# A change to a kernel

A Trainium2 kernel in raw Bass. Each change is traced through the code before it is run; then its result is given, and at the end why.

## The inputs

From the reference program:

~~~python
kernel_name = 'mk_adaln_attn_ffn_d1_seqx_r8_4dcc5e'
~~~

The reference program's inputs, by name, type and shape:

~~~text
x: float32 [2, 512, 128]
cond_1024: float32 [2, 128]
L0_cond_Wx: float32 [128, 512]
L0_cond_Wh: float32 [128, 512]
L0_cond_b: float32 [512]
L0_attn_W_qkv: float32 [128, 384]
L0_attn_b_qkv: float32 [384]
L0_attn_ln_w: float32 [128]
L0_attn_ln_b: float32 [128]
L0_cond2_W_z: float32 [128, 128]
L0_cond2_U_z: float32 [128, 128]
L0_cond2_C_z: float32 [128, 128]
L0_cond2_b_z: float32 [128]
L0_cond2_W_r: float32 [128, 128]
L0_cond2_U_r: float32 [128, 128]
L0_cond2_C_r: float32 [128, 128]
L0_cond2_b_r: float32 [128]
L0_cond2_W: float32 [128, 128]
L0_cond2_U: float32 [128, 128]
L0_cond2_C: float32 [128, 128]
L0_cond2_b: float32 [128]
L0_ffn_gate: float32 [128, 8]
L0_ffn_W1: float32 [8, 128, 256]
L0_ffn_b1: float32 [8, 256]
L0_ffn_W2: float32 [8, 256, 128]
L0_ffn_b2: float32 [8, 128]
~~~

## The kernel

This version passes the check below. Parts that the changes do not touch are left out, as marked.

~~~python
from contextlib import ExitStack
import concourse.bass as bass
from concourse import mybir
F32 = mybir.dt.float32
BF16 = mybir.dt.bfloat16
FP16 = mybir.dt.float16
ALU = mybir.AluOpType
ACT = mybir.ActivationFunctionType
AX = mybir.AxisListType
D = 128
SPAN = 32
LN_EPS = 1e-5
NE, HID = 8, 256
EULER = 2.718281828459045
HSCALE = 4096.0
GRID = 1.5 * 2.0 ** 24
PARTS_W, PARTS_H = 3, 2
PROD_FIRST = [(2, 0), (1, 0), (0, 0)]
PROD_SECOND = [(1, 1), (0, 1)]
PROD_X = [(2, 0), (1, 1), (0, 2), (1, 0), (0, 1), (0, 0)]
def adaln_kernel(nc: bass.Bass, t_in, out: bass.AP):
    B, T, _ = t_in["x"].shape
    C = SPAN
    NCH = T // C
    SEG = 2 * C
    NSEG = T // SEG
    LAG = 12
    FIRST = C + LAG
    R = C * B
    TOK = T * B
    NT = TOK // 128
    TILE = 128 // B
    KH = HID // 128
    HALF = 512
    assert TILE == SEG and KH == 2
    LH = 0
    GH = LH + 4 * D
    QKV = GH + 3 * D
    NSTATE = QKV + 3 * D
    LX = NSTATE
    GX = LX + 4 * D
    NW = GX + 3 * D
    SCORE_SCALE = 1.0 / float(D * SPAN) ** 0.5
    with ExitStack() as ctx:
        def sb(name, shape, dt=F32):
            return ctx.enter_context(nc.sbuf_tensor(name, shape, dt))
        def pb(name, shape=(128, 512)):
            return ctx.enter_context(nc.psum_tensor(name, list(shape), F32))
        def sem(name):
            return ctx.enter_context(nc.semaphore(name))
        wall = sb("wall", [128, NW])
        wrest = sb("wrest", [128, NW])
        wparts = sb("wparts", [128, PARTS_W, NW], BF16)
        cw = sb("cw", [128, 3 * D])
        condT = sb("condT", [128, B])
        xrows = sb("xrows", [R, NCH, D])
        xrest = sb("xrest", [128, TOK])
        xTparts = sb("xTparts", [128, 3, TOK + R], BF16)
        xchunk = sb("xchunk", [128, 3, R], BF16)
        ident = sb("ident", [128, 128])
        lnw = sb("lnw", [R, D])
        lnb = sb("lnb", [R, D])
        bqk = sb("bqk", [128, 2])
        bv = sb("bv", [2 * R, D])
        bias_in = sb("bias_in", [B, 7 * D])
        bias_sum = sb("bias_sum", [B, 7 * D])
        bias_rest = sb("bias_rest", [B, 7 * D])
        bias_p = sb("bias_p", [B, 7 * D], BF16)
        bias_rows = sb("bias_rows", [128, 7 * D], BF16)
        onehot = sb("onehot", [128, C, B], BF16)
        batch_rows = sb("batch_rows", [B, C * 2, B])
        mask = sb("mask", [128, R])
        neghalf = sb("neghalf", [R, 1])
        lstm_h = [sb(f"lstm_h{p}", [128, SEG + 1, B, 3], FP16) for p in range(PARTS_H)]
        l_gates = sb("l_gates", [128, 3, B, 3])
        l_g = sb("l_g", [128, B, 3])
# ... lines 77 to 82 left out
        wneg = sb("wneg", [128, 2, 2 * D], BF16)
# ... lines 84 to 131 left out
        def lstm_pre(c, g):
            return g_pre[c] if g == 3 else ifo_pre[c][:, :, g, :]
        zc_pre = [p[:, 0:2 * R].rearrange("p (t g b) -> p t g b", g=2, b=B) for p in p_zc]
        xT_bank = [p_a, p_b]
        p_vz, p_same = p_rg[1], p_zc[1]
        def expert_banks(last):
            return (p_lstm[0], p_lstm[1]) if last else (p_a, p_b)
        tail_banks = p_lstm + p_rg
        tail_out_banks = p_zc
        lstm_w_in = sem("lstm_w_in")
        rest_w_in = sem("rest_w_in")
        cond_in = sem("cond_in")
        small_in = sem("small_in")
        SMALL = 8
        x_in = sem("x_in")
        ffn_in = sem("ffn_in")
        x2_saved = sem("x2_saved")
        stored = sem("stored")
        pool_step = sem("pool_step")
        dve_step = sem("dve_step")
        ident_ready = sem("ident_ready")
        batch_rows_ready = sem("batch_rows_ready")
        consts_ready = sem("consts_ready")
        same_pre = sem("same_pre")
        mask_same = sem("mask_same")
        mask_ready = sem("mask_ready")
        xT_pre = sem("xT_pre")
        xT_ready = sem("xT_ready")
        vz_pre = sem("vz_pre")
        first_pre = sem("first_pre")
        bias_ready = sem("bias_ready")
        lstm_w_ready = sem("lstm_w_ready")
        rest_w_ready = sem("rest_w_ready")
        seg_sems = []
        def seg_sem(name):
            seg_sems.append(sem(name))
            return seg_sems[-1]
        lstm_h1_ready = seg_sem("lstm_h1_ready")
        lstm_h2_ready = seg_sem("lstm_h2_ready")
# ... lines 171 to 231 left out
        tail_gT_pre = sem("tail_gT_pre")
        tail_gT_ready = sem("tail_gT_ready")
        tail_hid_pre = sem("tail_hid_pre")
        tail_hid_ready = sem("tail_hid_ready")
        tail_eo_pre = sem("tail_eo_pre")
        tail_acc_ready = sem("tail_acc_ready")
        block = ctx.enter_context(nc.Block())
        def w(part, col):
            return wparts[:, part, col:col + D]
        def seg_end(eng, n):
            eng.drain().then_inc(seg_done, 1)
            eng.wait_ge(seg_go, n + 1)
            eng.sem_inc(seg_entered, 1)
        def lstm_place(i):
            return i // C, i % C
        def gru_place(i):
            t = i - C - LAG + SEG
            return t // C % 2, t % C
        def before(i):
            return i if i else SEG
        def attentions(first, last):
            return [(C, 0)] if first else [(0, -1)] if last else [(0, -1), (C, 0)]
        def gru_steps(first, last):
            return range(FIRST, SEG) if first else range(C + LAG) if last else range(SEG)
        def expert_work(first, last):
            if first:
                return {}
            work = [("gates", 0, 0), ("bias", 0, 0)]
            for e in range(NE):
                work += [("hidden", e, j) for j in range(KH)] + [("out", e, j) for j in range(KH)]
            if last:
                steps = range(1, C + LAG)
            else:
                steps = list(range(LAG, C)) + [C + LAG] + list(range(C + LAG + 2, SEG))
            return dict(zip(steps, work))
        LOGITS = C + LAG + 1
        GATE_STEPS = {i: j for j, i in enumerate([LOGITS + 1, LOGITS + 2, LOGITS + 3] + list(range(LOGITS + 5, LOGITS + 16)))}
        @block.sync
        def _(sp):
            def load(dst, src, s):
                sp.dma_start(dst, src).then_inc(s, 16)
            load(wall[:, LX:LX + 4 * D], t_in["L0_cond_Wx"], lstm_w_in)
            load(wall[:, LH:LH + 4 * D], t_in["L0_cond_Wh"], lstm_w_in)
            load(wall[:, QKV:QKV + 3 * D], t_in["L0_attn_W_qkv"], rest_w_in)
            for g, n in enumerate(("L0_cond2_U_r", "L0_cond2_U_z", "L0_cond2_U")):
                load(wall[:, GH + g * D:GH + (g + 1) * D], t_in[n], rest_w_in)
            for g, n in enumerate(("L0_cond2_W_r", "L0_cond2_W_z", "L0_cond2_W")):
                load(wall[:, GX + g * D:GX + (g + 1) * D], t_in[n], rest_w_in)
            load(gate_w[:, :], t_in["L0_ffn_gate"], ffn_in)
            load(w1[:, :, :], t_in["L0_ffn_W1"].rearrange("e d h -> d e h"), ffn_in)
            load(w2[:, :, :, :], t_in["L0_ffn_W2"].rearrange("e (k p) d -> p e k d", p=128), ffn_in)
            sp.dma_start(b1[:, :, :], t_in["L0_ffn_b1"].rearrange("e (k p) -> p e k", p=128),
                         allow_slow_non_contiguous=True).then_inc(ffn_in, 16)
            load(b2[:, :], t_in["L0_ffn_b2"], ffn_in)
            def end_segment(n):
                sp.wait_ge(seg_done, 4 * (n + 1))
                sp.sem_inc(seg_clearing, 1)
                sp.sem_clear(range(seg_sems[0].num, seg_sems[-1].num + 1))
                sp.drain().then_inc(seg_go, 1)
            def save_x2(n, first, last):
                for k, (_, c) in enumerate(attentions(first, last)):
                    sp.wait_ge(x2_ready, k + 1)
                    half = c % 2 * R
                    sp.dma_start(x2all[half:half + R, bass.ds(n + 1 + c, 1), :].rearrange("r n d -> r (n d)"),
                                 x2rows[:, :]).then_inc(x2_saved, 16)
            def slot(n):
                return x2all[:, bass.ds(n - 1, 1), :].rearrange("r n d -> r (n d)")
            save_x2(0, True, False)
            end_segment(0)
            with sp.Fori(1, NSEG) as n:
                sp.wait_ge(x2_saved, 16 * (2 * n - 1))
                sp.dma_start(acc[:, :], slot(n)).then_inc(acc_in, 16)
                save_x2(n, False, False)
                sp.wait_ge(acc_ready, NE + 1)
                sp.dma_start(slot(n), acc[:, :]).then_inc(acc_saved, 16)
                sp.wait_ge(acc_saved, 16)
                end_segment(n)
            save_x2(NSEG, False, True)
            def store(lo, hi):
                for b in range(B):
                    sp.dma_start(out[b, lo * TILE:hi * TILE, :].rearrange("(k t) d -> t k d", t=TILE),
                                 x2all[b:128:B, lo + 1:hi + 1, :]).then_inc(stored, 16)
            store(0, NT - 2)
            sp.wait_ge(acc_ready, NE + 1)
            store(NT - 2, NT - 1)
            sp.wait_ge(tail_acc_ready, NE + 1)
            store(NT - 1, NT)
            sp.wait_ge(stored, 16 * 3 * B)
        @block.gpsimd
        def _(pool):
# ... lines 322 to 342 left out
            pool.memset(xTparts[:, :, TOK:], 0.0)
            pool.memset(gathered[:, :, :], 0.0)
            pool.memset(x2all[:, 0, :], 0.0)
            pool.memset(gates[:, :], 0.0)
            pool.memset(euler[:, :], EULER)
            pool.memset(l_gates[:, :, :, :], 0.0)
            pool.memset(l_c[:, :, :], 0.0)
            pool.memset(l_g[:, :, :], 0.0)
            pool.memset(g_mul[:, :, :], 0.0)
            pool.memset(g_add[:, :, :], 0.0).then_inc(pool_step, 1)
            pool.wait_ge(pool_step, 7)
            pool.memset(lstm_h[0][:, :, :, 0], -HSCALE)
            pool.memset(g_rh1[:, :, 1], -1.0)
            pool.memset(g_mul[:, :, 4:6], 1.0)
            pool.memset(g_add[:, :, 4], GRID)
            pool.memset(g_add[:, :, 5], -GRID)
            pool.memset(g_add[:, :, 1], HSCALE).then_inc(consts_ready, 1)
            pool.wait_ge(consts_ready, 1)
            pool.wait_ge(mask_same, 1)
            pool.affine_select(out=mask[0:R, :], in_=mask[0:R, :], compare_op=ALU.is_gt, fill=0.0, base=0,
                               pattern=[[-1, R]], channel_multiplier=1).then_inc(mask_ready, 1)
            pool.affine_select(out=mask[R:2 * R, :], in_=mask[R:2 * R, :], compare_op=ALU.is_ge, fill=0.0, base=0,
                               pattern=[[1, R]], channel_multiplier=-1).then_inc(mask_ready, 1)
            def segment(n, first, last):
                atts = attentions(first, last)
                def residual(k):
                    if k:
                        pool.wait_ge(x2_ready, k)
                    pool.tensor_tensor(xln[:, :], xrows[:, bass.ds(2 * n + atts[k][1], 1), :].rearrange("r n d -> r (n d)"),
                                       lnb[:, :], ALU.add).then_inc(xln_ready, 1)
                    pool.wait_ge(xln_ready, k + 1)
                def next_inputs(k):
                    if k:
                        pool.wait_ge(lstm_in_used, k)
                    pool.tensor_copy(xchunk[:, :, :], xTparts[:, :, bass.ds((2 * n + 1 + k) * R, R)]).then_inc(xchunk_ready, 1)
                def inv_std(k):
                    pool.wait_ge(var_ready, k + 1)
                    pool.tensor_tensor(rstd[:, :], var_eps[:, :], neghalf[:, :], ALU.pow).then_inc(rstd_ready, 1)
                    pool.wait_ge(rstd_ready, k + 1)
                def gather(lo, hi, step):
                    pool.tensor_copy(gathered[:, step:step + hi - lo, :], gru_hf[:, lo + 1:hi + 1, :, 3]).then_inc(gathering, 1)
                if not first:
                    pool.tensor_copy(tile_h[:, :], gathered[:, :, :].rearrange("p t b -> p (t b)")).then_inc(tile_moved, 1)
                    pool.wait_ge(tile_moved, 1)
                    gather(FIRST, SEG, 0)
                if not last:
                    next_inputs(0)
                residual(0)
                if first:
                    next_inputs(1)
                inv_std(0)
                if not first and not last:
                    next_inputs(1)
                if not first:
                    pool.wait_ge(gru_hf_ready, C)
                    gather(0, C, SEG - FIRST)
                    if not last:
                        residual(1)
                        inv_std(1)
                    pool.wait_ge(gru_hf_ready, C + LAG)
                    gather(C, C + LAG, SEG - LAG)
                if not first and not last:
                    pool.wait_ge(gate_step, 3)
                    pool.tensor_tensor(exps[:, :], euler[:, :], expo[:, :], ALU.pow).then_inc(exps_ready, 1)
                if not last:
                    seg_end(pool, n)
            pool.wait_ge(x_in, 16 * B)
            pool.wait_ge(small_in, 16 * SMALL)
            pool.wait_ge(xT_ready, 1)
            pool.wait_ge(mask_ready, 2)
            pool.wait_ge(first_pre, 1)
            segment(0, True, False)
            with pool.Fori(1, NSEG) as n:
                segment(n, False, False)
            segment(NSEG, False, True)
            pool.wait_ge(tail_gate_step, 3)
            pool.tensor_tensor(exps[:, :], euler[:, :], expo[:, :], ALU.pow).then_inc(tail_exps_ready, 1)
        @block.scalar
        def _(act):
            for b in range(B):
                act.dma_start(xrows[b:R:B, :, :], t_in["x"][b].rearrange("(n t) d -> t n d", t=C)).then_inc(x_in, 16)
            act.dma_start(condT[:, :], t_in["cond_1024"].rearrange("b d -> d b"),
                          allow_slow_non_contiguous=True).then_inc(cond_in, 16)
            for g, n in enumerate(("L0_cond2_C_r", "L0_cond2_C_z", "L0_cond2_C")):
                act.dma_start(cw[:, g * D:(g + 1) * D], t_in[n]).then_inc(cond_in, 16)
            n_small = 0
            def small(dst, src):
                act.dma_start(dst, src).then_inc(small_in, 16)
                return 1
            n_small += small(bias_in[:, 0:4 * D], t_in["L0_cond_b"].partition_broadcast(B))
            for g, n in enumerate(("L0_cond2_b_r", "L0_cond2_b_z", "L0_cond2_b")):
                n_small += small(bias_in[:, (4 + g) * D:(5 + g) * D], t_in[n].partition_broadcast(B))
            n_small += small(lnw[:, :], t_in["L0_attn_ln_w"].partition_broadcast(R))
            n_small += small(lnb[:, :], t_in["L0_attn_ln_b"].partition_broadcast(R))
            act.dma_start(bqk[:, :], t_in["L0_attn_b_qkv"][0:2 * D].rearrange("(k p) -> p k", p=128),
                          allow_slow_non_contiguous=True).then_inc(small_in, 16)
            n_small += 1
            n_small += small(bv[R:2 * R, :], t_in["L0_attn_b_qkv"][2 * D:3 * D].partition_broadcast(R))
            assert n_small == SMALL
            def query(k):
                act.wait_ge(q_pre_ready, k)
                act.activation(qT[:, :], p_a[:, 0:R], ACT.Identity, bias=bqk[:, 0:1]).then_inc(q_ready, 1)
            def move_keys(k):
                act.wait_ge(s_pre_ready, k)
                act.activation(kT[:, 0:R], kT[:, R:2 * R], ACT.Copy).then_inc(keys_moved, 1)
            def move_values(k):
                act.wait_ge(o_ready, k)
                act.activation(vrows[0:R, :], vrows[R:2 * R, :], ACT.Copy).then_inc(values_moved, 1)
            side = {1: query, 4: move_keys, 5: move_values}
            def relu(e, j, last):
                act.wait_ge(hid_pre, KH * e + j + 1)
                act.activation(hidden[:, j, :], expert_banks(last)[0][:, 0:128], ACT.Relu, bias=b1[:, e, j:j + 1],
                               scale=1.0 / HSCALE).then_inc(hid_ready, 1)
            def segment(n, first, last):
                steps = gru_steps(first, last)
                starts = [a for a, _ in attentions(first, last)]
                work = expert_work(first, last)
                for i in range(C + LAG if last else SEG):
                    for k, a in enumerate(starts):
                        if i - a in side:
                            side[i - a](k + 1)
                    what, e, j = work.get(i - 1, ("", 0, 0))
                    if what == "hidden":
                        relu(e, j, last)
                    if i in steps:
                        s = i - steps[0] + 1
                        c, t = gru_place(i)
                        act.wait_ge(gru_r_pre_ready, s)
                        act.activation(gru_hf[:, before(i), :, 2], r_pre[c][:, t, :], ACT.Sigmoid).then_inc(gru_r_ready, 1)
                        act.wait_ge(gru_z_pre_ready, s)
                        act.activation(g_zc[:, :], zc_pre[c][:, t, 0, :], ACT.Sigmoid, scale=-1.0).then_inc(gru_zc_ready, 1)
                        act.activation(g_mul[:, :, 2], zc_pre[c][:, t, 0, :], ACT.Sigmoid).then_inc(gru_z_ready, 1)
                    if not last:
                        c, t = lstm_place(i)
                        j = 3 * B * t
                        act.wait_ge(lstm_ifo_pre_ready, i + 1)
                        act.activation(l_gates[:, :, :, 0].rearrange("p g b -> p (g b)"), p_lstm[c][:, j:j + 3 * B], ACT.Sigmoid).then_inc(lstm_sig_ready, 1)
                        act.wait_ge(lstm_g_pre_ready, i + 1)
                        act.activation(l_g[:, :, 1], g_pre[c][:, t, :], ACT.Tanh).then_inc(lstm_g_ready, 1)
                    if i in steps:
                        c, t = gru_place(i)
                        act.wait_ge(gru_c_pre_ready, s)
                        act.activation(g_mul[:, :, 3], zc_pre[c][:, t, 1, :], ACT.Tanh).then_inc(gru_t_ready, 1)
                    if not last:
                        act.wait_ge(lstm_c_ready, i + 1)
                        act.activation(l_gates[:, 2, :, 1], l_c[:, :, 1], ACT.Tanh).then_inc(lstm_tc_ready, 1)
                if not last:
                    seg_end(act, n)
            act.wait_ge(consts_ready, 1)
            act.wait_ge(small_in, 16 * SMALL)
            segment(0, True, False)
            act.wait_ge(ffn_in, 16 * 5)
            with act.Fori(1, NSEG) as n:
                segment(n, False, False)
            segment(NSEG, False, True)
            for i in range(KH * NE):
                act.wait_ge(tail_hid_pre, i + 1)
                act.activation(tail_hidden[:, i // KH, i % KH, :], tail_banks[i % 4][:, 0:128], ACT.Relu,
                               bias=b1[:, i // KH, i % KH:i % KH + 1], scale=1.0 / HSCALE).then_inc(tail_hid_ready, 1)
        @block.vector
        def _(dve):
            def link(ins, n=[0]):
                n[0] += 1
                ins.then_inc(dve_step, 1)
                dve.wait_ge(dve_step, n[0])
            def split3(parts, src, rest, scale=None):
                if scale is None:
                    link(dve.tensor_copy(parts[0], src))
                    link(dve.tensor_tensor(rest, src, parts[0], ALU.subtract))
                else:
                    link(dve.tensor_scalar(parts[0], src, scale, None, ALU.mult))
                    link(dve.scalar_tensor_tensor(out=rest, in0=src, scalar=scale, in1=parts[0],
                                                  op0=ALU.mult, op1=ALU.subtract))
                link(dve.tensor_copy(parts[1], rest))
                return dve.tensor_tensor(parts[2], rest, parts[1], ALU.subtract)
            def split_w(lo, hi, scale=None):
                return split3([wparts[:, p, lo:hi] for p in range(3)], wall[:, lo:hi], wrest[:, lo:hi], scale)
            link(dve.memset(bias_rows[:, :], 0.0))
            link(dve.memset(top[:, :], -1.0))
            dve.wait_ge(lstm_w_in, 32)
            split_w(LX, LX + 4 * D).then_inc(lstm_w_ready, 1)
            for h in range(TOK // HALF):
                dve.wait_ge(xT_pre, (h + 1) * (HALF // R))
                ins = split3([xTparts[:, p, h * HALF:(h + 1) * HALF] for p in range(3)], xT_bank[h][:, :],
                             xrest[:, h * HALF:(h + 1) * HALF])
                link(ins)
            link(dve.tensor_copy(xchunk[:, :, :], xTparts[:, :, 0:R]))
            dve.sem_inc(xT_ready, 1)
            split_w(LH, LH + 4 * D, 1.0 / HSCALE).then_inc(lstm_w_ready, 1)
            dve.wait_ge(small_in, 16 * SMALL)
            dve.wait_ge(vz_pre, 1)
            link(dve.tensor_copy(bias_sum[:, 0:4 * D], bias_in[:, 0:4 * D]))
            link(dve.tensor_tensor(bias_sum[:, 4 * D:7 * D], p_vz[0:B, 0:3 * D], bias_in[:, 4 * D:7 * D], ALU.add))
            link(dve.tensor_copy(bias_p[:, :], bias_sum[:, :]))
            link(dve.tensor_copy(bias_rows[0:B, :], bias_p[:, :]))
            link(dve.tensor_tensor(bias_rest[:, :], bias_sum[:, :], bias_p[:, :], ALU.subtract))
            link(dve.tensor_copy(bias_p[:, :], bias_rest[:, :]))
            link(dve.tensor_copy(bias_rows[32:32 + B, :], bias_p[:, :]))
            dve.tensor_tensor(bias_rows[64:64 + B, :], bias_rest[:, :], bias_p[:, :], ALU.subtract).then_inc(bias_ready, 1)
            dve.wait_ge(same_pre, 1)
            dve.tensor_scalar(mask[:, :], p_same[:, 0:R], SCORE_SCALE, None, ALU.mult).then_inc(mask_same, 1)
            dve.wait_ge(rest_w_in, 16 * 7)
            link(split_w(GH, NSTATE, 1.0 / HSCALE))
            dve.tensor_scalar(wneg[:, :, :], wparts[:, 0:2, GH:GH + 2 * D], -1.0, None, ALU.mult)
            split_w(GX, NW).then_inc(rest_w_ready, 1)
            dve.wait_ge(consts_ready, 1)
            dve.wait_ge(mask_ready, 2)
            def scan(out_, mul, op, other):
                def flat(x):
                    return x.rearrange("p b k -> p (b k)")
                return dve.tensor_tensor_scan(flat(out_), flat(mul), flat(other), 0.0, ALU.mult, op)
            def gru_gates(i, s):
                was = gru_hf[:, before(i), :, :]
                dve.wait_ge(gru_r_ready, s)
                dve.tensor_tensor(g_rh1[:, :, 3], was[:, :, 2], was[:, :, 3], ALU.mult).then_inc(gru_rh1_ready, 1)
                dve.wait_ge(gru_rh1_ready, s)
                scan(g_rh2[:, :, :], was, ALU.subtract, g_rh1[:, :, :]).then_inc(gru_rh2_ready, 1)
                dve.wait_ge(gru_zc_ready, s)
                dve.tensor_tensor(g_add[:, :, 3], g_zc[:, :], was[:, :, 3], ALU.mult).then_inc(gru_kept_ready, 1)
            def gru_state(i, s, kept, last):
                if kept and i == FIRST:
# ... lines 564 to 566 left out
                if last:
                    dve.wait_ge(gru_kept_ready, s)
                scan(now, g_mul[:, :, :], ALU.add, g_add[:, :, :]).then_inc(gru_hf_ready, 1)
                scan(gru_h1[:, :, :], g_mul[:, :, :], ALU.add, g_add[:, :, :]).then_inc(gru_h1_ready, 1)
                dve.wait_ge(gru_hf_ready, s)
                dve.scalar_tensor_tensor(out=gru_h2[:, :], in0=now[:, :, 4], scalar=GRID, in1=now[:, :, 3],
                                         op0=ALU.subtract, op1=ALU.subtract).then_inc(gru_h2_ready, 1)
            def lstm_cell(i):
                dve.wait_ge(lstm_sig_ready, i + 1)
                dve.tensor_tensor(l_gates[:, 0, :, 1], l_gates[:, 1, :, 0], l_c[:, :, 1], ALU.mult).then_inc(lstm_fc_ready, 1)
                dve.wait_ge(lstm_fc_ready, i + 1)
                dve.wait_ge(lstm_g_ready, i + 1)
                scan(l_c[:, :, :], l_g[:, :, :], ALU.add, l_gates[:, 0, :, :]).then_inc(lstm_c_ready, 1)
            l_out = l_gates[:, :, :, :].rearrange("p g b k -> p (g b k)")[:, 2 * 3 * B - 1:3 * 3 * B - 1]
            def lstm_state(i):
                dve.wait_ge(lstm_tc_ready, i + 1)
                dve.scalar_tensor_tensor(out=lstm_h[0][:, i + 1, :, 2], in0=l_gates[:, 2, :, 0], scalar=HSCALE,
                                         in1=l_gates[:, 2, :, 1], op0=ALU.mult, op1=ALU.mult).then_inc(lstm_h1_ready, 1)
                dve.wait_ge(lstm_h1_ready, i + 1)
                dve.tensor_tensor_scan(lstm_h[1][:, i + 1, :, :].rearrange("p b k -> p (b k)"), l_out,
                                       lstm_h[0][:, i + 1, :, :].rearrange("p b k -> p (b k)"), 0.0,
                                       ALU.mult, ALU.subtract).then_inc(lstm_h2_ready, 1)
            def keys(k, saved):
                if k > 1:
                    dve.wait_ge(keys_moved, k - 1)
                dve.wait_ge(k_pre_ready, k)
                dve.tensor_scalar(kT[:, R:2 * R], p_b[:, 0:R], bqk[:, 1:2], None, ALU.add).then_inc(k_ready, 1)
            def values(k, saved):
                if k > 1:
                    dve.wait_ge(values_moved, k - 1)
                dve.wait_ge(v_pre_ready, k)
                dve.tensor_tensor(vrows[R:2 * R, :], p_a[R:2 * R, 0:D], bv[R:2 * R, :], ALU.add).then_inc(v_ready, 1)
            def masked_scores(k, saved):
                dve.wait_ge(s_pre_ready, k)
                dve.tensor_tensor(sT[:, :], p_b[:, 0:R], mask[:, :], ALU.mult).then_inc(s_ready, 1)
            def ln_stats(k, saved):
                dve.wait_ge(o_ready, k)
                dve.bn_stats(stats[:, :], p_b[0:R, 0:D]).then_inc(ln_step, 1)
            def ln_variance(k, saved):
                dve.wait_ge(ln_step, 3 * k - 2)
                dve.bn_aggr(aggr[:, :], stats[:, :]).then_inc(ln_step, 1)
# ... lines 608 to 620 left out
            def split_a(k, saved):
                dve.wait_ge(x2T_ready, k)
                dve.tensor_copy(x2parts[0][:, :], p_a[:, 0:R]).then_inc(x2p_ready, 1)
            def split_b(k, saved):
                dve.wait_ge(x2p_ready, 3 * k - 2)
                dve.tensor_tensor(x2rest[:, :], p_a[:, 0:R], x2parts[0][:, :], ALU.subtract).then_inc(x2_split, 1)
            def split_c(k, saved):
                dve.wait_ge(x2_split, k)
                dve.tensor_copy(x2parts[1][:, :], x2rest[:, :]).then_inc(x2p_ready, 1)
            def split_d(k, saved):
                dve.wait_ge(x2p_ready, 3 * k - 1)
                dve.tensor_tensor(x2parts[2][:, :], x2rest[:, :], x2parts[1][:, :], ALU.subtract).then_inc(x2p_ready, 1)
# ... lines 633 to 662 left out
            def expert_sums(what, e, j, last):
# ... lines 664 to 668 left out
                elif what == "bias":
                    dve.wait_ge(eo_pre, 1)
                    if last:
                        dve.wait_ge(x2_saved, 16 * (NCH - 1))
                    else:
                        dve.wait_ge(acc_in, 16)
                    dve.tensor_tensor(total, bank_e[:, 0:D], total, ALU.add).then_inc(acc_ready, 1)
                elif what == "out" and j == KH - 1:
                    dve.wait_ge(eo_pre, e + 2)
                    dve.wait_ge(acc_ready, e + 1)
                    dve.scalar_tensor_tensor(out=total, in0=bank_e[:, 0:D], scalar=gates[:, e:e + 1], in1=total,
                                             op0=ALU.mult, op1=ALU.add).then_inc(acc_ready, 1)
            def segment(n, first, last):
                steps = gru_steps(first, last)
                atts = attentions(first, last)
                kept = not first
                work = expert_work(first, last)
                for i in range(C + LAG if last else SEG):
                    for k, (a, c) in enumerate(atts):
                        for piece in side.get(i - a, []):
                            piece(k + 1, None if first else 16 * (2 * n + c))
                    if i - 1 in work:
                        expert_sums(*work[i - 1], last)
                    if not first and not last and i in GATE_STEPS:
                        next_gates(GATE_STEPS[i])
                    if i in steps:
                        gru_gates(i, i - steps[0] + 1)
                    if not last:
                        lstm_cell(i)
                    if i in steps:
                        gru_state(i, i - steps[0] + 1, kept, last)
                    if not last:
                        lstm_state(i)
                if not last:
                    seg_end(dve, n)
# ... lines 704 to 715 left out
            dve.tensor_copy(gates_T[:, :], p_a[0:NE, 0:128]).then_inc(tail_gT_ready, 1)
            dve.wait_ge(x2_saved, 16 * NCH)
            dve.wait_ge(tail_eo_pre, 1)
            last_tile = x2all[:, NT, :]
            dve.tensor_tensor(last_tile, p_b[:, 0:D], last_tile, ALU.add).then_inc(tail_acc_ready, 1)
            for e in range(NE):
                dve.wait_ge(tail_eo_pre, e + 2)
                dve.wait_ge(tail_acc_ready, e + 1)
                dve.scalar_tensor_tensor(out=last_tile, in0=tail_out_banks[e % 2][:, 0:D], scalar=gates[:, e:e + 1],
                                         in1=last_tile, op0=ALU.mult, op1=ALU.add).then_inc(tail_acc_ready, 1)
        @block.tensor
        def _(pe):
            def mm(out_, lhsT, rhs, start=False):
                return pe.matmul(out_, lhsT, rhs, start=start, stop=True, skip_group_check=True)
            def by_step(x):
                return x.rearrange("p (t b) -> p t b", b=B)
            def lstm_from_x(c, g):
                mm(lstm_pre(c, g), bias_rows[:, g * D:(g + 1) * D], onehot[:, :, :], start=(g in (3, 0)))
                for a, b in PROD_X:
                    ins = mm(lstm_pre(c, g), w(a, LX + g * D), by_step(xchunk[:, b, :]))
                return ins
            def gru_outs(c):
                return [r_pre[c], zc_pre[c][:, :, 0, :], zc_pre[c][:, :, 1, :]]
            pe.wait_ge(ident_ready, 1)
            pe.wait_ge(x_in, 16 * B)
            for n in range(NCH):
                h, j = n * R // HALF, n * R % HALF
                pe.transpose(xT_bank[h][:, j:j + R], xrows[:, n, :], ident[0:R, 0:R]).then_inc(xT_pre, 1)
            pe.wait_ge(cond_in, 16 * 4)
            mm(p_vz[0:B, 0:3 * D], condT[:, :], cw[:, :], start=True).then_inc(vz_pre, 1)
            pe.wait_ge(batch_rows_ready, 1)
            batches = batch_rows[:, :, :].rearrange("p t b -> p (t b)")
            mm(p_same[:, 0:R], batches, batches[:, 0:R], start=True).then_inc(same_pre, 1)
            pe.wait_ge(bias_ready, 1)
            pe.wait_ge(consts_ready, 1)
            pe.wait_ge(lstm_w_ready, 2)
            pe.wait_ge(xT_ready, 1)
            for g in (3, 0, 1, 2):
                lstm_from_x(0, g)
            for g in range(4):
                ins = mm(lstm_pre(0, g)[:, 0, :], wall[:, LH + g * D:LH + (g + 1) * D], condT[:, :])
            ins.then_inc(first_pre, 1)
            pe.wait_ge(rest_w_ready, 1)
            def lstm_products(i, gates, pairs):
                c, t = lstm_place(i)
                for g in gates:
                    for a, b in pairs:
                        ins = mm(lstm_pre(c, g)[:, t, :], w(a, LH + g * D), lstm_h[b][:, before(i), :, 2])
                return ins
# ... lines 765 to 772 left out
            def states(c):
                lo = 1 if c == 0 else 1 + C
                return [lstm_h[p][:, lo:lo + C, :, 2].rearrange("p t b -> p (t b)") for p in range(PARTS_H)]
            def queries_keys(k, c, last):
                if k == 2:
                    pe.wait_ge(hid_ready, sum(1 for i, x in expert_work(False, False).items() if i < C and x[0] == "hidden"))
                    pe.wait_ge(acc_ready, 1 + sum(1 for i, x in expert_work(False, False).items()
                                                  if i < C and x[0] == "out" and x[2] == KH - 1))
                for j, (out_, done) in enumerate(((p_a, q_pre_ready), (p_b, k_pre_ready))):
                    for m, (a, b) in enumerate(pairs):
                        ins = mm(out_[:, 0:R], w(a, QKV + j * D), states(c)[b], start=(m == 0))
                    ins.then_inc(done, 1)
            def values(k, c, last):
                pe.wait_ge(q_ready, k)
                for m, (a, b) in enumerate(pairs):
                    ins = mm(p_a[R:2 * R, 0:D], states(c)[b], w(a, QKV + 2 * D), start=(m == 0))
                ins.then_inc(v_pre_ready, 1)
            def scores(k, c, last):
                pe.wait_ge(k_ready, k)
                mm(p_b[:, 0:R], kT[:, :], qT[:, :], start=True).then_inc(s_pre_ready, 1)
            def output(k, c, last):
                pe.wait_ge(s_ready, k)
                pe.wait_ge(v_ready, k)
                mm(p_b[0:R, 0:D], sT[:, :], vrows[:, :], start=True).then_inc(o_ready, 1)
            def columns(k, c, last):
                pe.wait_ge(x2_ready, k)
                pe.transpose(p_a[:, 0:R], x2rows[:, :], ident[0:R, 0:R]).then_inc(x2T_ready, 1)
            def gru_from_x(part):
                def piece(k, c, last):
                    outs = gru_outs(c % 2)
                    if part == 0:
                        for g in range(3):
                            mm(outs[g], bias_rows[:, (4 + g) * D:(5 + g) * D], onehot[:, :, :],
                               start=(g == 1 or g == 0 and last))
                    pe.wait_ge(x2p_ready, 3 * (k - 1) + part + 1)
                    for g in range(3):
                        for a in range(3 - part):
                            mm(outs[g], w(a, GX + g * D), by_step(x2parts[part][:, :]))
# ... lines 811 to 813 left out
            AHEAD = {4: 3, 5: 0, 6: 1, 11: 2}
            def experts(what, e, j, last, logits_before):
# ... lines 816 to 818 left out
                elif what == "bias":
                    pe.wait_ge(gT_ready, 1)
                    mm(bank_e[:, 0:D], gates_T[:, :], b2[:, :], start=True).then_inc(eo_pre, 1)
                elif what == "hidden":
                    if e or j:
# ... lines 824 to 826 left out
                    if logits_before:
                        pe.wait_ge(gate_step, 1)
                    mm(bank_h[:, 0:128], w1[:, e, j * 128:(j + 1) * 128], tile_h[:, :], start=True).then_inc(hid_pre, 1)
                elif what == "out":
                    if j == 0:
# ... lines 832 to 834 left out
                    if j == KH - 1:
                        ins.then_inc(eo_pre, 1)
            def segment(n, first, last):
                steps = gru_steps(first, last)
                atts = attentions(first, last)
                work = expert_work(first, last)
                for i in range(C + LAG if last else SEG):
                    s = i - steps[0]
                    if i in steps:
                        if s:
                            pe.wait_ge(gru_h1_ready, s)
                        gru_products(i, 0, PROD_FIRST)
                        if s:
                            pe.wait_ge(gru_h2_ready, s)
                        gru_products(i, 0, PROD_SECOND).then_inc(gru_r_pre_ready, 1)
                        gru_products(i, 1, PROD_FIRST + PROD_SECOND).then_inc(gru_z_pre_ready, 1)
                    if not last:
                        if i:
                            pe.wait_ge(lstm_h1_ready, i)
                        lstm_products(i, range(3), PROD_FIRST)
                        if i:
                            pe.wait_ge(lstm_h2_ready, i)
                        lstm_products(i, range(3), PROD_SECOND).then_inc(lstm_ifo_pre_ready, 1)
                        if i in steps:
                            pe.wait_ge(gru_r_ready, s + 1)
                        lstm_products(i, [3], PROD_FIRST + PROD_SECOND).then_inc(lstm_g_pre_ready, 1)
                    if i in steps:
                        pe.wait_ge(gru_rh1_ready, s + 1)
                        pe.wait_ge(gru_z_ready, s + 1)
                        gru_products(i, 2, PROD_FIRST)
                    if i in steps:
                        pe.wait_ge(gru_rh2_ready, s + 1)
                        gru_products(i, 2, PROD_SECOND).then_inc(gru_c_pre_ready, 1)
                    for k, (a, c) in enumerate(atts):
                        if i - a in side:
                            side[i - a](k + 1, c, last)
                    if i in work:
                        experts(*work[i], last, not last and i > LOGITS)
                    if not first and not last and i == LOGITS:
                        pe.wait_ge(gathering, 3)
                        mm(p_a[:, 0:NE], gathered[:, :, :].rearrange("p t b -> p (t b)"), gate_w[:, :],
                           start=True).then_inc(logits_ready, 1)
                    if not last and i % C in AHEAD:
                        k, g = i // C + 1, AHEAD[i % C]
                        pe.wait_ge(xchunk_ready, k)
                        ins = lstm_from_x(k % 2, g)
                        if g == 2:
                            ins.then_inc(lstm_in_used, 1)
                if not last:
                    seg_end(pe, n)
# ... lines 885 to 910 left out
_INS = ["x", "cond_1024", "L0_cond_Wx", "L0_cond_Wh", "L0_cond_b", "L0_attn_W_qkv", "L0_attn_b_qkv",
# ... lines 912 to 914 left out
def kernel(**inputs):
# ... lines 916 to 920 left out
    arrays, t_in = {}, {}
    for name in _INS:
        a = _np.ascontiguousarray(inputs[name])
        arrays[f"in_{name}"] = a
        t_in[name] = nc.dram_tensor(f"in_{name}", a.shape, _mybir.dt.from_np(a.dtype), kind="ExternalInput").ap()
    out = nc.dram_tensor("out_0", inputs["x"].shape, _mybir.dt.float32, kind="ExternalOutput").ap()
# ... lines 927 to 930 left out
~~~

## The check

Each version is built for the chip and then run in the instruction-level simulator with its race detector on. The run must end, and the outputs must be finite and agree with the reference within bounds. A version can fail by a data race, a semaphore race, a deadlock, NaN or inf, wrong values, a read of memory that it has not written, or a refusal by the build. The simulator fills memory that was never written with NaN and refuses most reads of bytes that still belong to an earlier tile.

## Change 1, to the kernel above

~~~diff
--- before.py
+++ after.py
@@ -62,11 +62,13 @@
         lnb = sb("lnb", [R, D])
         bqk = sb("bqk", [128, 2])
         bv = sb("bv", [2 * R, D])
-        bias_in = sb("bias_in", [B, 7 * D])
-        bias_sum = sb("bias_sum", [B, 7 * D])
-        bias_rest = sb("bias_rest", [B, 7 * D])
-        bias_p = sb("bias_p", [B, 7 * D], BF16)
+        GROUPS = 3 * 32
+        condT3 = sb("condT3", [128, 3, 32])
+        bias_in = sb("bias_in", [GROUPS, 7 * D])
+        bias_sum = sb("bias_sum", [GROUPS, 3 * D])
+        bias_rest = sb("bias_rest", [GROUPS, 7 * D])
         bias_rows = sb("bias_rows", [128, 7 * D], BF16)
+        warm = sb("warm", [1, 1])
         onehot = sb("onehot", [128, C, B], BF16)
         batch_rows = sb("batch_rows", [B, C * 2, B])
         mask = sb("mask", [128, R])
@@ -142,7 +144,8 @@
         rest_w_in = sem("rest_w_in")
         cond_in = sem("cond_in")
         small_in = sem("small_in")
-        SMALL = 8
+        lstm_b_in = sem("lstm_b_in")
+        SMALL = 7
         x_in = sem("x_in")
         ffn_in = sem("ffn_in")
         x2_saved = sem("x2_saved")
@@ -156,12 +159,15 @@
         mask_same = sem("mask_same")
         mask_ready = sem("mask_ready")
         xT_pre = sem("xT_pre")
-        xT_ready = sem("xT_ready")
+        vz_ready = sem("vz_ready")
+        setup_step = sem("setup_step")
         vz_pre = sem("vz_pre")
         first_pre = sem("first_pre")
-        bias_ready = sem("bias_ready")
+        cond3_ready = sem("cond3_ready")
+        bias_rows_zero = sem("bias_rows_zero")
+        bias_step = sem("bias_step")
+        xchunk_first = sem("xchunk_first")
         lstm_w_ready = sem("lstm_w_ready")
-        rest_w_ready = sem("rest_w_ready")
         seg_sems = []
         def seg_sem(name):
             seg_sems.append(sem(name))
@@ -235,6 +241,7 @@
         tail_hid_ready = sem("tail_hid_ready")
         tail_eo_pre = sem("tail_eo_pre")
         tail_acc_ready = sem("tail_acc_ready")
+        SETUP_LATER = 2 * 4 + 3 * 4 + 1
         block = ctx.enter_context(nc.Block())
         def w(part, col):
             return wparts[:, part, col:col + D]
@@ -277,6 +284,7 @@
                 load(wall[:, GH + g * D:GH + (g + 1) * D], t_in[n], rest_w_in)
             for g, n in enumerate(("L0_cond2_W_r", "L0_cond2_W_z", "L0_cond2_W")):
                 load(wall[:, GX + g * D:GX + (g + 1) * D], t_in[n], rest_w_in)
+            sp.wait_ge(small_in, 16 * SMALL)
             load(gate_w[:, :], t_in["L0_ffn_gate"], ffn_in)
             load(w1[:, :, :], t_in["L0_ffn_W1"].rearrange("e d h -> d e h"), ffn_in)
             load(w2[:, :, :, :], t_in["L0_ffn_W2"].rearrange("e (k p) d -> p e k d", p=128), ffn_in)
@@ -346,6 +354,7 @@
             pool.memset(gates[:, :], 0.0)
             pool.memset(euler[:, :], EULER)
             pool.memset(l_gates[:, :, :, :], 0.0)
+            pool.memset(condT3[:, :, :], 0.0)
             pool.memset(l_c[:, :, :], 0.0)
             pool.memset(l_g[:, :, :], 0.0)
             pool.memset(g_mul[:, :, :], 0.0)
@@ -358,6 +367,20 @@
             pool.memset(g_add[:, :, 5], -GRID)
             pool.memset(g_add[:, :, 1], HSCALE).then_inc(consts_ready, 1)
             pool.wait_ge(consts_ready, 1)
+            def bias_parts(src, lo, hi, done):
+                rows, rest = bias_rows[0:GROUPS, lo:hi], bias_rest[:, lo:hi]
+                pool.tensor_copy(rows, src).then_inc(bias_step, 1)
+                pool.wait_ge(bias_step, done + 1)
+                pool.tensor_tensor(rest, src, rows, ALU.subtract).then_inc(bias_step, 1)
+                pool.wait_ge(bias_step, done + 2)
+                pool.tensor_copy(bias_rows[32:GROUPS, lo:hi], rest[32:GROUPS]).then_inc(bias_step, 1)
+                pool.wait_ge(bias_step, done + 3)
+                pool.tensor_tensor(bias_rows[64:GROUPS, lo:hi], rest[64:GROUPS], bias_rows[64:GROUPS, lo:hi],
+                                   ALU.subtract).then_inc(bias_step, 1)
+                pool.wait_ge(bias_step, done + 4)
+            pool.wait_ge(bias_rows_zero, 1)
+            pool.wait_ge(lstm_b_in, 16)
+            bias_parts(bias_in[:, 0:4 * D], 0, 4 * D, 0)
             pool.wait_ge(mask_same, 1)
             pool.affine_select(out=mask[0:R, :], in_=mask[0:R, :], compare_op=ALU.is_gt, fill=0.0, base=0,
                                pattern=[[-1, R]], channel_multiplier=1).then_inc(mask_ready, 1)
@@ -407,9 +430,11 @@
                 if not last:
                     seg_end(pool, n)
             pool.wait_ge(x_in, 16 * B)
+            pool.wait_ge(mask_ready, 2)
             pool.wait_ge(small_in, 16 * SMALL)
-            pool.wait_ge(xT_ready, 1)
-            pool.wait_ge(mask_ready, 2)
+            pool.wait_ge(vz_ready, 1)
+            bias_parts(bias_sum[:, :], 4 * D, 7 * D, 4)
+            pool.wait_ge(setup_step, 4)
             pool.wait_ge(first_pre, 1)
             segment(0, True, False)
             with pool.Fori(1, NSEG) as n:
@@ -421,6 +446,7 @@
         def _(act):
             for b in range(B):
                 act.dma_start(xrows[b:R:B, :, :], t_in["x"][b].rearrange("(n t) d -> t n d", t=C)).then_inc(x_in, 16)
+            act.dma_start(bias_in[:, 0:4 * D], t_in["L0_cond_b"].partition_broadcast(GROUPS)).then_inc(lstm_b_in, 16)
             act.dma_start(condT[:, :], t_in["cond_1024"].rearrange("b d -> d b"),
                           allow_slow_non_contiguous=True).then_inc(cond_in, 16)
             for g, n in enumerate(("L0_cond2_C_r", "L0_cond2_C_z", "L0_cond2_C")):
@@ -429,9 +455,8 @@
             def small(dst, src):
                 act.dma_start(dst, src).then_inc(small_in, 16)
                 return 1
-            n_small += small(bias_in[:, 0:4 * D], t_in["L0_cond_b"].partition_broadcast(B))
             for g, n in enumerate(("L0_cond2_b_r", "L0_cond2_b_z", "L0_cond2_b")):
-                n_small += small(bias_in[:, (4 + g) * D:(5 + g) * D], t_in[n].partition_broadcast(B))
+                n_small += small(bias_in[:, (4 + g) * D:(5 + g) * D], t_in[n].partition_broadcast(GROUPS))
             n_small += small(lnw[:, :], t_in["L0_attn_ln_w"].partition_broadcast(R))
             n_small += small(lnb[:, :], t_in["L0_attn_ln_b"].partition_broadcast(R))
             act.dma_start(bqk[:, :], t_in["L0_attn_b_qkv"][0:2 * D].rearrange("(k p) -> p k", p=128),
@@ -458,6 +483,8 @@
                 starts = [a for a, _ in attentions(first, last)]
                 work = expert_work(first, last)
                 for i in range(C + LAG if last else SEG):
+                    if first and i == C:
+                        act.wait_ge(small_in, 16 * SMALL)
                     for k, a in enumerate(starts):
                         if i - a in side:
                             side[i - a](k + 1)
@@ -489,7 +516,11 @@
                 if not last:
                     seg_end(act, n)
             act.wait_ge(consts_ready, 1)
-            act.wait_ge(small_in, 16 * SMALL)
+            act.activation(warm[:, :], neghalf[0:1, :], ACT.Sigmoid)
+            act.wait_ge(cond_in, 16 * 4)
+            for q in range(3):
+                ins = act.activation(condT3[:, q, 0:B], condT[:, :], ACT.Copy)
+            ins.then_inc(cond3_ready, 1)
             segment(0, True, False)
             act.wait_ge(ffn_in, 16 * 5)
             with act.Fori(1, NSEG) as n:
@@ -517,36 +548,44 @@
                 return dve.tensor_tensor(parts[2], rest, parts[1], ALU.subtract)
             def split_w(lo, hi, scale=None):
                 return split3([wparts[:, p, lo:hi] for p in range(3)], wall[:, lo:hi], wrest[:, lo:hi], scale)
-            link(dve.memset(bias_rows[:, :], 0.0))
+            dve.memset(bias_rows[:, :], 0.0).then_inc(bias_rows_zero, 1)
             link(dve.memset(top[:, :], -1.0))
+            dve.wait_ge(lstm_w_in, 16)
+            split_w(LX, LX + 4 * D).then_inc(lstm_w_ready, 1)
+            dve.wait_ge(xT_pre, 1)
+            xp = [xchunk[:, p, :] for p in range(3)]
+            split3(xp, xT_bank[0][:, 0:R], xrest[:, 0:R]).then_inc(xchunk_first, 1)
             dve.wait_ge(lstm_w_in, 32)
-            split_w(LX, LX + 4 * D).then_inc(lstm_w_ready, 1)
-            for h in range(TOK // HALF):
-                dve.wait_ge(xT_pre, (h + 1) * (HALF // R))
-                ins = split3([xTparts[:, p, h * HALF:(h + 1) * HALF] for p in range(3)], xT_bank[h][:, :],
-                             xrest[:, h * HALF:(h + 1) * HALF])
-                link(ins)
-            link(dve.tensor_copy(xchunk[:, :, :], xTparts[:, :, 0:R]))
-            dve.sem_inc(xT_ready, 1)
             split_w(LH, LH + 4 * D, 1.0 / HSCALE).then_inc(lstm_w_ready, 1)
-            dve.wait_ge(small_in, 16 * SMALL)
-            dve.wait_ge(vz_pre, 1)
-            link(dve.tensor_copy(bias_sum[:, 0:4 * D], bias_in[:, 0:4 * D]))
-            link(dve.tensor_tensor(bias_sum[:, 4 * D:7 * D], p_vz[0:B, 0:3 * D], bias_in[:, 4 * D:7 * D], ALU.add))
-            link(dve.tensor_copy(bias_p[:, :], bias_sum[:, :]))
-            link(dve.tensor_copy(bias_rows[0:B, :], bias_p[:, :]))
-            link(dve.tensor_tensor(bias_rest[:, :], bias_sum[:, :], bias_p[:, :], ALU.subtract))
-            link(dve.tensor_copy(bias_p[:, :], bias_rest[:, :]))
-            link(dve.tensor_copy(bias_rows[32:32 + B, :], bias_p[:, :]))
-            dve.tensor_tensor(bias_rows[64:64 + B, :], bias_rest[:, :], bias_p[:, :], ALU.subtract).then_inc(bias_ready, 1)
             dve.wait_ge(same_pre, 1)
             dve.tensor_scalar(mask[:, :], p_same[:, 0:R], SCORE_SCALE, None, ALU.mult).then_inc(mask_same, 1)
-            dve.wait_ge(rest_w_in, 16 * 7)
-            link(split_w(GH, NSTATE, 1.0 / HSCALE))
-            dve.tensor_scalar(wneg[:, :, :], wparts[:, 0:2, GH:GH + 2 * D], -1.0, None, ALU.mult)
-            split_w(GX, NW).then_inc(rest_w_ready, 1)
+            dve.wait_ge(vz_pre, 1)
+            dve.wait_ge(small_in, 16 * SMALL)
+            dve.tensor_tensor(bias_sum[:, :], p_vz[0:GROUPS, 0:3 * D], bias_in[:, 4 * D:7 * D], ALU.add).then_inc(vz_ready, 1)
             dve.wait_ge(consts_ready, 1)
-            dve.wait_ge(mask_ready, 2)
+            def split_later(parts, src, rest, scale=1.0):
+                return [lambda: dve.tensor_scalar(parts[0], src, scale, None, ALU.mult),
+                        lambda: dve.scalar_tensor_tensor(out=rest, in0=src, scalar=scale, in1=parts[0],
+                                                         op0=ALU.mult, op1=ALU.subtract),
+                        lambda: dve.tensor_copy(parts[1], rest),
+                        lambda: dve.tensor_tensor(parts[2], rest, parts[1], ALU.subtract)]
+            later = []
+            for h in range(TOK // HALF):
+                later += split_later([xTparts[:, p, h * HALF:(h + 1) * HALF] for p in range(3)], xT_bank[h][:, :],
+                                     xrest[:, h * HALF:(h + 1) * HALF])
+            for lo, scale in ((QKV, 1.0 / HSCALE), (GH, 1.0 / HSCALE), (GX, 1.0)):
+                later += split_later([wparts[:, p, lo:lo + 3 * D] for p in range(3)], wall[:, lo:lo + 3 * D],
+                                     wrest[:, lo:lo + 3 * D], scale)
+            later += [lambda: dve.tensor_scalar(wneg[:, :, :], wparts[:, 0:2, GH:GH + 2 * D], -1.0, None, ALU.mult)]
+            assert len(later) == SETUP_LATER <= C
+            def setup_later(i):
+                if i == 0:
+                    dve.wait_ge(xT_pre, NCH)
+                elif i == 2 * 4:
+                    dve.wait_ge(rest_w_in, 16 * 9)
+                if i:
+                    dve.wait_ge(setup_step, i)
+                later[i]().then_inc(setup_step, 1)
             def scan(out_, mul, op, other):
                 def flat(x):
                     return x.rearrange("p b k -> p (b k)")
@@ -684,6 +723,10 @@
                 kept = not first
                 work = expert_work(first, last)
                 for i in range(C + LAG if last else SEG):
+                    if first and i < len(later):
+                        setup_later(i)
+                    if first and i == C:
+                        dve.wait_ge(mask_ready, 2)
                     for k, (a, c) in enumerate(atts):
                         for piece in side.get(i - a, []):
                             piece(k + 1, None if first else 16 * (2 * n + c))
@@ -741,21 +784,22 @@
             for n in range(NCH):
                 h, j = n * R // HALF, n * R % HALF
                 pe.transpose(xT_bank[h][:, j:j + R], xrows[:, n, :], ident[0:R, 0:R]).then_inc(xT_pre, 1)
-            pe.wait_ge(cond_in, 16 * 4)
-            mm(p_vz[0:B, 0:3 * D], condT[:, :], cw[:, :], start=True).then_inc(vz_pre, 1)
             pe.wait_ge(batch_rows_ready, 1)
             batches = batch_rows[:, :, :].rearrange("p t b -> p (t b)")
             mm(p_same[:, 0:R], batches, batches[:, 0:R], start=True).then_inc(same_pre, 1)
-            pe.wait_ge(bias_ready, 1)
+            pe.wait_ge(bias_step, 4)
             pe.wait_ge(consts_ready, 1)
-            pe.wait_ge(lstm_w_ready, 2)
-            pe.wait_ge(xT_ready, 1)
+            pe.wait_ge(xchunk_first, 1)
             for g in (3, 0, 1, 2):
                 lstm_from_x(0, g)
+            pe.wait_ge(cond_in, 16 * 4)
+            pe.wait_ge(lstm_w_in, 32)
             for g in range(4):
                 ins = mm(lstm_pre(0, g)[:, 0, :], wall[:, LH + g * D:LH + (g + 1) * D], condT[:, :])
             ins.then_inc(first_pre, 1)
-            pe.wait_ge(rest_w_ready, 1)
+            pe.wait_ge(cond3_ready, 1)
+            mm(p_vz[0:GROUPS, 0:3 * D], condT3[:, :, :].rearrange("p q r -> p (q r)"), cw[:, :], start=True).then_inc(vz_pre, 1)
+            pe.wait_ge(lstm_w_ready, 2)
             def lstm_products(i, gates, pairs):
                 c, t = lstm_place(i)
                 for g in gates:
@@ -839,6 +883,9 @@
                 atts = attentions(first, last)
                 work = expert_work(first, last)
                 for i in range(C + LAG if last else SEG):
+                    if first and i == C:
+                        pe.wait_ge(setup_step, SETUP_LATER)
+                        pe.wait_ge(bias_step, 8)
                     s = i - steps[0]
                     if i in steps:
                         if s:
~~~

### Trace

**Step 1. The hunks in order.**
- Buffers: `condT3`, `warm` are new. `bias_in`, `bias_sum`, `bias_rest` take 96 rows, `bias_sum` is 3*D wide, and `bias_p` goes.
- Semaphores: `lstm_b_in`, `vz_ready`, `setup_step`, `cond3_ready`, `bias_rows_zero`, `bias_step`, `xchunk_first` are new. `xT_ready`, `bias_ready`, `rest_w_ready` go. `SMALL` becomes 7, and `SETUP_LATER` = 8+12+1 = 21.
- sync: the FFN loads wait for `small_in`.
- gpsimd: a memset of `condT3`, `bias_parts` twice, new waits before segment 0.
- scalar: the LSTM bias load moves to `lstm_b_in`; a warm activation; three copies into `condT3`; the `small_in` wait moves to i == C.
- vector: split order changes. The xT, QKV, GH, GX splits and `wneg` become the 21 `later` pieces, one per step of segment 0.
- tensor: the `p_vz` matmul moves after `first_pre`; the waits change; i == C waits for `setup_step` 21 and `bias_step` 8.

**Step 2. Sizes.** `assert TILE == SEG` with SEG = 64 gives B = 2 and R = 64. `HALF` is 512, so `later` holds 4 pieces per half of xT, 12 weight pieces and 1 for `wneg`. The assertion on 21 is consistent with two halves, so TOK = 1024 and NCH = 16.

**Step 3. Counts of the small loads.** With the LSTM bias moved out, `small_in` receives three GRU biases, `lnw`, `lnb`, `bqk`, `bv`: seven. `SMALL = 7` and `assert n_small == SMALL` agree. `cond_in` receives condT and three C matrices, so 64 is its full total. These close.

**Step 4. `bias_step`.** Each `bias_parts` call increments four times and waits to done+1 through done+4. The first reaches 4 and the second, with done = 4, reaches 8. The tensor engine waits for 4 before `lstm_from_x(0, g)` and 8 at i == C. The first call waits for `bias_rows_zero` and `lstm_b_in` 16, a semaphore with one DMA. For rows 32 to 63 the result is the second part and for rows 64 to 95 the third. Rows 96 to 127 keep the DVE zero. The arithmetic is right. The operands `bias_rows[32:GROUPS]` start at partition 32 and span 64 partitions; the Trainium skill does not say whether that span is limited.

**Step 5. `p_vz`.** The matmul reads `condT3` after `cond3_ready`, which the third scalar copy raises; the memset precedes `consts_ready`, on which the scalar engine waits. Output is 96 partitions by 384 columns of one bank. The DVE waits for `vz_pre` 1 and `small_in` 112 before `bias_sum`. The bank is written again only behind the tensor engine's wait for `xchunk_ready`, which the pool raises after `vz_ready`. The padded columns are zero, and a zero row plus the bias is harmless beside the sparse `onehot`. This closes on printed waits, `onehot`'s initialisation being left out.

**Step 6. `dve.wait_ge(lstm_w_in, 16)`.** The increments come from two DMAs issued back to back:
`load(wall[:, LX:LX + 4 * D], t_in["L0_cond_Wx"], lstm_w_in)` and
`load(wall[:, LH:LH + 4 * D], t_in["L0_cond_Wh"], lstm_w_in)`.
Does 16 mean Wx has landed? The Trainium skill's DMA page says that up to 16 engines each post their own increment, and that two DMAs in flight sharing a semaphore can fill one another's count. Early increments of Wh can therefore meet the 16 while part of Wx is missing, and `split_w(LX, LX + 4 * D)` then reads unfinished bytes. The former wait was 32, the full total. The hazard stays open, but depends on the order in which engines finish; no line closes it.

**Step 7. DVE set-up chain.** After the LX split, `xchunk_first` follows on the same in-order engine. The tensor engine's wait for it before `lstm_from_x` also lies after the LX parts in queue order. The LH split waits for 32, and `pe.wait_ge(lstm_w_ready, 2)` precedes the products that read its parts. `mask_same` and `vz_ready` follow. None waits on something behind itself: `same_pre` is raised before the tensor engine's first DVE-dependent wait, and `vz_pre` needs `bias_step` 4, `xchunk_first`, `cond_in`, `lstm_w_in` and `cond3_ready`, none of which needs `vz_ready`. No cycle here.

**Step 8. `setup_later`, by hand.** At i = 0 the DVE waits `xT_pre` 16, which 16 transposes supply; piece 0 raises `setup_step` to 1. At i = 1 it waits for 1. At i = 7 it waits for 7 and raises 8. The pool's `setup_step` 4 is met after the first half, covering xT columns 0 to 511 for the early chunks.

At i = 8 the code runs `elif i == 2 * 4: dve.wait_ge(rest_w_in, 16 * 9)`, which needs 144. The old wait was `16 * 7`. What increments `rest_w_in`? The sync block is printed whole there: one QKV load, three for GH (`L0_cond2_U_r`, `L0_cond2_U_z`, `L0_cond2_U`), three for GX. That is 7 DMAs, 112. The diff adds none; the only other loads into `wall`, Wx and Wh, go to `lstm_w_in`. The nine loads together would be 144, but they are split over two semaphores.

Could an omitted line supply two more? The unchanged code waited for 112 as the total of the seven loads, whose destinations cover QKV, GH and GX entirely. No line shown supplies more.

**Step 9. Consequence.** The DVE stops at step 8 of segment 0, before `lstm_cell(8)`, with `rest_w_in` at 112. `lstm_c_ready` stays at 8, so the scalar engine waits for 9. The tensor engine waits for `lstm_h1_ready` 9 at i = 9. The pool waits for `var_ready` or its segment end, and sync for `x2_ready` 1 in `save_x2(0, True, False)`. Nothing can raise `rest_w_in` again.

**Step 10. Remaining places.** `wneg` is piece 20 and reads GH parts made by pieces 12 to 15, with `setup_step` waits between. `dve.wait_ge(mask_ready, 2)` at i == C precedes the masked scores. The scalar `small_in` wait at C precedes `query`. These would hold if reached.

**Step 11. Weighing.** The unreachable 144 stops the DVE on every schedule. The shared 16 of step 6 is met earlier in program order, but bites only by finish order or if the detector objects to the mixed count. The certain fault ranks first: the forecast is a hang in segment 0 at step 8, with a semaphore race over `lstm_w_in` as the main rival.

Verdict before the run: it deadlocks (chance of passing: 3 in 100).

### Result

The version was refused by the build.

~~~text
AssertionError: TensorCopy input 0 (bias_rest) accesses 64 partitions starting at partition 32; an SBUF/PSUM operand of a non-DMA instruction must start at partition 0 (up to 128 partitions), 64 (up to 64) or 32 or 96 (up to 32)
  line 974, in kernel: adaln_kernel(nc, t_in, out)
  line 328, in adaln_kernel: @block.gpsimd
  line 383, in _: bias_parts(bias_in[:, 0:4 * D], 0, 4 * D, 0)
  line 376, in bias_parts: pool.tensor_copy(bias_rows[32:GROUPS, lo:hi], rest[32:GROUPS]).then_inc(bias_step, 1)
~~~

## Trying a fix

The build refuses the first `bias_parts` call. Its third instruction copies `rest[32:GROUPS]`; `GROUPS` is 96, so the operand takes 64 partitions from 32, where the message allows up to 32. The output slice `bias_rows[32:GROUPS, lo:hi]` has the same form. The new helper brought the line in. The repair must cover rows 32 to 63 and 64 to 95 separately, keeping four increments per call. The `64:GROUPS` operands are legal. Two printed faults lie behind the refusal. Seven loads give `rest_w_in` 112, never `16 * 9`. The Wx wait for 16 shares its semaphore with Wh, whose increments are ordered neither after that wait nor after Wx's increments. Wh needs its own semaphore, which keeps the early Wx split.

~~~diff
--- before.py
+++ after.py
@@ -142,4 +142,5 @@
         tail_out_banks = p_zc
         lstm_w_in = sem("lstm_w_in")
+        lstm_wh_in = sem("lstm_wh_in")
         rest_w_in = sem("rest_w_in")
         cond_in = sem("cond_in")
@@ -279,5 +280,5 @@
                 sp.dma_start(dst, src).then_inc(s, 16)
             load(wall[:, LX:LX + 4 * D], t_in["L0_cond_Wx"], lstm_w_in)
-            load(wall[:, LH:LH + 4 * D], t_in["L0_cond_Wh"], lstm_w_in)
+            load(wall[:, LH:LH + 4 * D], t_in["L0_cond_Wh"], lstm_wh_in)
             load(wall[:, QKV:QKV + 3 * D], t_in["L0_attn_W_qkv"], rest_w_in)
             for g, n in enumerate(("L0_cond2_U_r", "L0_cond2_U_z", "L0_cond2_U")):
@@ -374,5 +375,6 @@
                 pool.tensor_tensor(rest, src, rows, ALU.subtract).then_inc(bias_step, 1)
                 pool.wait_ge(bias_step, done + 2)
-                pool.tensor_copy(bias_rows[32:GROUPS, lo:hi], rest[32:GROUPS]).then_inc(bias_step, 1)
+                pool.tensor_copy(bias_rows[32:64, lo:hi], rest[32:64])
+                pool.tensor_copy(bias_rows[64:GROUPS, lo:hi], rest[64:GROUPS]).then_inc(bias_step, 1)
                 pool.wait_ge(bias_step, done + 3)
                 pool.tensor_tensor(bias_rows[64:GROUPS, lo:hi], rest[64:GROUPS], bias_rows[64:GROUPS, lo:hi],
@@ -556,5 +558,5 @@
             xp = [xchunk[:, p, :] for p in range(3)]
             split3(xp, xT_bank[0][:, 0:R], xrest[:, 0:R]).then_inc(xchunk_first, 1)
-            dve.wait_ge(lstm_w_in, 32)
+            dve.wait_ge(lstm_wh_in, 16)
             split_w(LH, LH + 4 * D, 1.0 / HSCALE).then_inc(lstm_w_ready, 1)
             dve.wait_ge(same_pre, 1)
@@ -583,5 +585,5 @@
                     dve.wait_ge(xT_pre, NCH)
                 elif i == 2 * 4:
-                    dve.wait_ge(rest_w_in, 16 * 9)
+                    dve.wait_ge(rest_w_in, 16 * 7)
                 if i:
                     dve.wait_ge(setup_step, i)
@@ -794,5 +796,5 @@
                 lstm_from_x(0, g)
             pe.wait_ge(cond_in, 16 * 4)
-            pe.wait_ge(lstm_w_in, 32)
+            pe.wait_ge(lstm_wh_in, 16)
             for g in range(4):
                 ins = mm(lstm_pre(0, g)[:, 0, :], wall[:, LH + g * D:LH + (g + 1) * D], condT[:, :])
~~~

Both copies now start at a permitted partition and span 32. The first has no increment of its own, but the second follows it on the same engine, and `bias_step` still reaches 4 and 8. `lstm_wh_in` and the 112 remove the shared count and the hang. The remaining risks are the left-out initialisation of `onehot`, now multiplied by nonzero padding rows, and an ordering fault in the rearranged set-up. A pass is more likely than not. Chance of passing: 73 in 100.

The patched version failed with a data race.

~~~text
PsumBankConflict: PSUM bank conflict (core 0): DVE READ(p_a) and the earlier PE WRITE(p_a) both use PSUM bank 6, partitions 0-31, and nothing orders them: the earlier instruction is PE instruction #8 and engine DVE is only synchronized with PE instructions through #1. Two engines may not access one 2048-byte PSUM bank within the same 32-partition quadrant at the same time, reads included and whether or not their bytes overlap (here partitions 0-127 on PE and 0-127 on DVE): the bank is one single-ported RAM per partition and the hardware does not arbitrate. On trn2 the NEFF runs to completion and NRT reports TRAINIUM_NC_ERROR_TYPE_PSUM_COLLISION (NRT_EXEC_COMPLETED_WITH_ERR, code 1004), a colliding read can return corrupted data and a colliding Activation or DVE write is mostly dropped; measured for every pairing of a PE write, an Activation read or write and a DVE read or write in one block, clean across quadrants and across banks. Order the two with a semaphore wait, or put them on different banks. (neuron-cc's scheduler fences such pairs, in a pass concourse does not run; Tile seri
~~~

### A second try, on top of the first

The build now passes, so the first try's cause was right; a fault that the refusal hid now shows. The DVE reads `p_a` in bank 6, behind PE instruction #1 only, and nothing orders that read after PE #8, which writes that bank. With `HALF` 512 and `R` 64, the first eight transposes fill `xT_bank[0]`, which is `p_a`. The change's `dve.wait_ge(xT_pre, 1)` counts one of them, then `split3` reads columns 0 to 63. Their bytes are ready, but transposes two to eight use the same bank and quadrants. The wait must count all `HALF // R`; the remaining transposes go to `p_b`. The later pieces already wait for `NCH`, and the tensor engine reuses `p_a` and `p_b` only after `setup_step` 21. The message is cut at its end.

~~~diff
--- before.py
+++ after.py
@@ -555,5 +555,5 @@
             dve.wait_ge(lstm_w_in, 16)
             split_w(LX, LX + 4 * D).then_inc(lstm_w_ready, 1)
-            dve.wait_ge(xT_pre, 1)
+            dve.wait_ge(xT_pre, HALF // R)
             xp = [xchunk[:, p, :] for p in range(3)]
             split3(xp, xT_bank[0][:, 0:R], xrest[:, 0:R]).then_inc(xchunk_first, 1)
~~~

A count of 8 orders every write to bank 6 before the read, and the transposes wait only for `ident_ready` and `x_in`, so no cycle arises. `p_same` and `p_vz` are read after their own semaphores; the next write to the `p_vz` bank likely follows `xchunk_ready`, which the pool raises after `vz_ready`. Left-out bank views and the `onehot` set-up could still hide a conflict or wrong values, which keeps the chance below certainty. Chance of passing: 80 in 100.

The patched version passed the check.

The run confirms that waiting for `HALF // R` transposes removes the bank conflict; the patched version was not run on a chip. The patch cures both reported faults. It gives up starting the first `xchunk` split while transposes two to eight still write `p_a`. No run tested alone the separate semaphore for Wh or the count of 112, though both follow from the printed loads. No other printed place needs mending.

## Why change 1 failed

The rule for the refusal comes from the message: a compute operand's start partition limits its span, and a start at 32 allows 32 partitions. The earlier kernel was protected because it wrote `bias_rows[32:32 + B, :]`, two rows.

The second fault rests on the PSUM page of the Trainium skill: two engines may not use one bank in one quadrant at once, even at disjoint bytes. The earlier kernel waited for `(h + 1) * (HALF // R)` transposes, a whole bank, before it read.

On a chip. The build refuses this version, so no program exists and nothing reaches a chip.

The trace in hindsight. Step 4 is where the forecast failed. It named `bias_rows[32:GROUPS]` with start 32 and span 64, left open whether that span is limited, and moved on, so the final weighing never counted it. The printed `GROUPS = 3 * 32` beside the passing kernel's two-row slice gave reason to keep the new span as a build risk.

The 144 against seven loads (step 8) and the shared `lstm_w_in` (step 6) follow from the printed code, but no run showed either, since the build refused the version first and the first try mended both.

Step 7 treated the early `xchunk` split only as a matter of queue order. It missed that `dve.wait_ge(xT_pre, 1)` lets the DVE read `xT_bank[0]` while later transposes still write that bank. The first try's run reported exactly that.

Step 9 put the pool at `var_ready` or its segment end. In segment 0 `next_inputs(1)` comes before `inv_std(0)`, so the pool would stop at `pool.wait_ge(lstm_in_used, 1)`, which the tensor engine raises only at step 11.

To carry over. When a change widens a compute operand from a few rows to a block of partitions, check each operand's start together with its span: by this message a start at 32 or 96 allows at most 32 partitions, a start at 64 at most 64, and no start but these and 0 is allowed. Rank a build refusal ahead of any run-time hang. When a change lowers a wait on another engine's PSUM writes, count every write to the bank in the quadrants that the access touches, not only those whose bytes are read.
